# A change to a kernel

A Trainium2 kernel in Tile for eight cores. Each change is traced through the code before it is run; then its result is given, and at the end why.

## The inputs

From the reference program:

~~~python
kernel_name = 'mk_decoder_postln_d1_seqx_r4_3c0ffb'
~~~

The reference program's inputs, by name, type and shape, before any split over the cores:

~~~text
x: bfloat16 [16, 512, 256]
ctx_512: bfloat16 [16, 64, 128]
L0_attn_pre_norm_w: bfloat16 [256]
L0_attn_in_proj_w: bfloat16 [768, 256]
L0_attn_short_w: bfloat16 [768, 1, 3]
L0_attn_short_b: bfloat16 [768]
L0_attn_log_poles: bfloat16 [256, 16, 1]
L0_attn_residues: bfloat16 [256, 16]
L0_attn_D_skip: bfloat16 [256]
L0_attn_out_proj_w: bfloat16 [256, 256]
L0_attn_post_norm_w: bfloat16 [256]
L0_attn_l1_w: bfloat16 [672, 256]
L0_attn_l2_w: bfloat16 [672, 256]
L0_attn_l3_w: bfloat16 [256, 672]
L0_xattn_Wk: bfloat16 [256, 256]
L0_xattn_bk: bfloat16 [256]
L0_xattn_Wq: bfloat16 [256, 256]
L0_xattn_bq: bfloat16 [256]
L0_xattn_Wv: bfloat16 [256, 256]
L0_xattn_bv: bfloat16 [256]
L0_xattn_Wck: bfloat16 [128, 256]
L0_xattn_bck: bfloat16 [256]
L0_xattn_Wcq: bfloat16 [256, 256]
L0_xattn_bcq: bfloat16 [256]
L0_xattn_Wcv: bfloat16 [128, 256]
L0_xattn_bcv: bfloat16 [256]
L0_xattn_Wp: bfloat16 [256, 256]
L0_xattn_bp: bfloat16 [256]
L0_ffn_U1: bfloat16 [256, 64]
L0_ffn_V1: bfloat16 [64, 1024]
L0_ffn_b1: bfloat16 [1024]
L0_ffn_U2: bfloat16 [1024, 64]
L0_ffn_V2: bfloat16 [64, 256]
L0_ffn_b2: bfloat16 [256]
~~~

## The kernel

This version passes the check below. Parts that the changes do not touch are left out, as marked.

~~~python
from contextlib import ExitStack
import concourse.bass as bass
import concourse.tile as tile
from concourse import mybir
from concourse.libnrt import (
    PhysicalAddress,
    get_dma_mask_from_physical,
    logical_to_physical_core_id,
)
BF = mybir.dt.bfloat16
F32 = mybir.dt.float32
I32 = mybir.dt.int32
ACTF = mybir.ActivationFunctionType
ALU = mybir.AluOpType
AX = mybir.AxisListType
POOL = mybir.EngineType.Pool
BY = ((), (1, 3))
R_LO, R_HI = 1e-25, 1e25
def input_shard_spec():
    ax = ("core_a", "core_b", "hbm")
    return {"x": (ax, None, None), "ctx_512": (ax, None, None)}
class Kern:
    def __init__(self, tc, ins, outs):
        self.tc, self.nc, self.ins, self.outs = tc, tc.nc, ins, outs
        self.ev = 0
        self.forced = None
    def order(self, cur, prev):
        if prev is not None:
            self.tc.add_manual_dep(
                cur.ins,
                prev.ins.name,
                mybir.DependencyInfo(mybir.DependencyClass.NoSync, mybir.DependencyReason.DATA),
                reason="psum bank group order",
            )
    def mm(self, chain, out, lhsT, rhs, start, stop, **kw):
        i = self.nc.tensor.matmul(out, lhsT=lhsT, rhs=rhs, start=start, stop=stop, **kw)
        return self.link(chain, i)
    def link(self, chain, i):
        self.order(i, chain[0])
        if self.forced is not None:
            if self.forced[0] is not chain[0]:
                self.order(i, self.forced[0])
            self.forced[0] = i
        chain[0] = i
        return i
    def tr(self, chain, out, in_, ident):
        i = self.nc.tensor.transpose(out, in_, ident)
        return self.link(chain, i)
    def evict(self, out, in_, scale=None):
        nc = self.nc
        self.ev += 1
# ... lines 52 to 61 left out
def kernel(tc, ins, outs):
    nc = tc.nc
    K = Kern(tc, ins, outs)
    order, mm, tr, evict = K.order, K.mm, K.tr, K.evict
    out = outs[0]
    V, A, P = nc.vector, nc.scalar, nc.gpsimd
    L = "L0_attn_"
    X = "L0_xattn_"
    Fp = "L0_ffn_"
    with ExitStack() as es:
        cst = es.enter_context(tc.tile_pool(name="cst", bufs=1))
        wk = es.enter_context(tc.tile_pool(name="wk", bufs=2))
        dram = es.enter_context(tc.tile_pool(name="dram", bufs=1, space=bass.MemoryType.DRAM))
        ps = es.enter_context(tc.tile_pool(name="ps", bufs=4, space=bass.MemoryType.PSUM))
        def C(shape, dt, name):
            return cst.tile(shape, dt, name=name)
        es1 = ExitStack()
        p1 = es1.enter_context(tc.tile_pool(name="p1", bufs=1))
        def C1(shape, dt, name, tag=None):
            return p1.tile(shape, dt, name=name, tag=tag or name)
        ident = C([128, 128], BF, "ident")
        P.memset(ident[:], 1.0)
        P.affine_select(out=ident[:], in_=ident[:], pattern=[[-1, 128]], compare_op=ALU.is_equal,
                        fill=0.0, base=0, channel_multiplier=1)
# ... lines 86 to 102 left out
        def load_x(b):
            nc.sync.dma_start(out=xs[b][:], in_=ins["x"][b].rearrange("(j p) c -> p j c", p=128))
# ... lines 105 to 150 left out
        hmask = C([128, 8], F32, "hmask")
# ... lines 152 to 155 left out
        last = {}
        def rsqrt(dst, src, mul, eps, n):
            t = wk.tile([128, 4], F32, tag="rsq", name="rsq", bufs=4)
            last["rsq"] = V.tensor_scalar(t[:, :n], src, mul, eps, op0=ALU.mult, op1=ALU.add)
            return P.tensor_tensor(dst, t[:, :n], nhalf[:, :n], op=ALU.pow)
        ptv = ps.tile([128, 26], BF, tag="mm", name="ptv")
        ch = [None]
# ... lines 163 to 168 left out
        def sw(k, m):
            return vA[:, 6 * k + m : 6 * k + m + 1]
        def sb(m):
            return vA[:, 18 + m : 19 + m]
        xnT = C1([128, 2, 2, 514], BF, "xnT")
        V.memset(xnT[:, :, :, 0:2], 0.0)
        for b in range(2):
            rstd = wk.tile([128, 4], F32, tag="rstd", name="rstd", bufs=4)
            ss = wk.tile([128, 4], F32, tag="ss", name="ss", bufs=4)
            junk = wk.tile([128, 256], BF, tag="junk", name="junk")
            for j in range(4):
                if j < 2:
                    A.activation(junk[:], xs[b][:, j, :], ACTF.Square, accum_out=ss[:, j : j + 1])
                else:
                    st = wk.tile([128, 6], F32, tag="st", name="st", bufs=4)
                    mv = wk.tile([128, 2], F32, tag="mv1", name="mv", bufs=4)
                    V.bn_stats(st[:], xs[b][:, j, :])
                    V.bn_aggr(mv[:], st[:])
                    m2 = wk.tile([128, 1], F32, tag="m2", name="m2", bufs=4)
# ... lines 188 to 190 left out
            xn = wk.tile([128, 4, 256], BF, tag="xn", name="xn")
            for j in range(4):
                xlast = V.tensor_scalar(xn[:, j, :], xs[b][:, j, :], rstd[:, j : j + 1], None, op0=ALU.mult)
            pt = ps.tile([128, 2, 512], BF, tag="mm", name="pt")
# ... lines 195 to 203 left out
        for i, m in enumerate(taps):
            for k in range(3):
                V.tensor_scalar(diag[:, i, k, :], ident[:], sw(k, m), None, op0=ALU.mult)
            for k in range(2):
                pt = ps.tile([128, 384], F32, tag="mm", name="ptw")
# ... lines 209 to 211 left out
        for k in range(2):
            pt = ps.tile([128, 512], BF, tag="mm", name="ptw")
# ... lines 214 to 217 left out
        ptb = ps.tile([128, 24], BF, tag="mm", name="ptb")
        tr([None], ptb[:], vrB[:], ident[0:24, 0:24])
        vB = C([128, 24], F32, "vB")
# ... lines 221 to 242 left out
        HP = dram.tile([4, 64, 64], BF, name="HP")
# ... lines 244 to 250 left out
        W = {}
# ... lines 252 to 284 left out
        EC = C1([128, 32, 32], F32, "EC")
# ... lines 286 to 297 left out
        U = C1([128, 2, 32, 2, 16], BF, "U")
        def proj1(m, b):
            pz = ps.tile([128, 512], F32, tag="big" if m >= 2 else "mm", name="pz", bufs=2 if m >= 2 else 4)
            ch = [None]
            for k in range(2):
                mm(ch, pz[:], inT[:, k, 128 * m : 128 * m + 128], xnT[:, k, b, 2:514], k == 0, k == 1)
            return pz
        def proj3(i, b, tag, bufs):
            pz = ps.tile([128, 512], F32, tag=tag, name="pz", bufs=bufs)
            ch = [None]
            for k in range(2):
                for t in range(3):
                    mm(ch, pz[:], inT3[:, k, i, 128 * t : 128 * t + 128], xnT[:, k, b, t : t + 512],
                       k == 0 and t == 0, k == 1 and t == 2)
            return pz
        for b in range(2):
            for h in (1, 0):
                pz = proj3(h, b, "mm", 4)
                v = wk.tile([128, 512], BF, tag="v", name="v")
                alast = A.activation(v[:], pz[:], ACTF.Identity, bias=sb(4 + h))
                m = 2 + h
                a = wk.tile([128, 512], BF, tag="xv", name="a")
# ... lines 320 to 330 left out
        for b in range(2):
            for h in range(2):
# ... lines 333 to 335 left out
                for k in (1, 0):
                    s = 2 - k
                    tk = wk.tile([128, 512], BF, tag="tk", name="tk", bufs=4)
# ... lines 339 to 341 left out
        kcm = C([128, 2, 2, 4, 2, 64], BF, "kcm")
        Vc = C([128, 2, 8, 34], BF, "Vc")
        row0 = C([128, 256], BF, "row0")
        achain = [tlast]
        def actf(*args, **kw):
            i = A.activation(*args, **kw)
            order(i, achain[0])
            achain[0] = i
        kfs = []
        def mask_keys():
            for g in range(2):
                for i in range(8):
                    V.tensor_scalar(kcm[:, :, g, i // 2, i % 2, :], kfs[g][:], hmask[:, i : i + 1], None, op0=ALU.mult)
        def cross_kv():
            pt = ps.tile([128, 128], BF, tag="mm", name="ptw")
# ... lines 357 to 359 left out
            for g in range(2):
                pk = ps.tile([128, 2, 64], F32, tag="mm", name="pk")
                mm([None], pk[:].rearrange("p b t -> p (b t)"), W["Wck"][:, 128 * g : 128 * g + 128],
                   ctxT[:, :, 0, :], True, True)
                kf = wk.tile([128, 2, 64], BF, tag="kf", name="kf")
# ... lines 365 to 369 left out
            for b in range(2):
                pv = ps.tile([128, 8, 2, 16], F32, tag="mm", name="pvc")
# ... lines 372 to 379 left out
            pb = ps.tile([128, 256], F32, tag="mm", name="pb")
# ... lines 381 to 385 left out
        def table(func):
            actf(dummy[:], nhalf[:, 0:1], func)
        SB = C1([128, 32, 2, 16], BF, "SB")
        SBm = [C1([128, 32, 2, 16], BF, f"SBm{h}") for h in range(2)]
        for d0 in range(2):
            pS = ps.tile([128, 16, 32], F32, tag="mm", name="pS")
# ... lines 392 to 406 left out
        for h in range(2):
            pY = ps.tile([128, 32, 2, 16], F32, tag="big", name="pY", bufs=2)
# ... lines 409 to 415 left out
        pt = ps.tile([128, 2, 256], BF, tag="mm", name="ptw")
        ch = [None]
# ... lines 418 to 427 left out
        for b in range(2):
            ycs = []
            for h in range(2):
                yc = wk.tile([128, 512], F32, tag="yc", name="yc")
# ... lines 432 to 446 left out
        for i in range(2):
            t = C([128, 2, 672], BF, f"lT{i}")
            for k in range(2):
                pt = ps.tile([128, 672], BF, tag="mm", name="ptw")
# ... lines 451 to 456 left out
        at = es.enter_context(tc.tile_pool(name="at", bufs=2, reuse_waits="tile"))
        fin = C([128, 2, 4, 256], BF, "fin")
        every = C([128, 7, 2, 4, 256], BF, "every")
        Vaug = C([128, 2, 4, 16, 17], BF, "Vaug")
        P.memset(Vaug[:, :, :, :, 16:17], 1.0)
        def layer_norm(pr, dst, act=False, after=None):
            mv = wk.tile([128, 2, 2], F32, tag="mv", name="mv", bufs=4)
            for i in range(2):
                st = wk.tile([128, 6], F32, tag="st", name="st", bufs=4)
                order(V.bn_stats(st[:], pr[i][:]), after)
                V.bn_aggr(mv[:, i, :], st[:])
            rstd = wk.tile([128, 2], F32, tag="lrstd", name="lrstd", bufs=4)
            rl = rsqrt(rstd[:], mv[:, :, 1], 1.0, 1e-5, 2)
            if act:
                nm = wk.tile([128, 1], F32, tag="nm", name="nm", bufs=4)
                V.tensor_scalar(nm[:], mv[:, 1, 0:1], rstd[:, 1:2], -1.0, op0=ALU.mult, op1=ALU.mult)
                A.activation(dst[:, 1, :], pr[1][:], ACTF.Identity, scale=rstd[:, 1:2], bias=nm[:])
            for i in range(1 if act else 2):
                V.tensor_scalar(dst[:, i, :], pr[i][:], mv[:, i, 0:1], rstd[:, i : i + 1],
                                op0=ALU.subtract, op1=ALU.mult)
            return rl
        def half_transposed(t, src, hf):
            pt = ps.tile([128, 2, 256], BF, tag="mm", name="pt")
            ch = [None]
            for k in range(2):
                for i in range(2):
                    tr(ch, pt[:, k, 128 * i : 128 * i + 128], src[:, 2 * hf + i, 128 * k : 128 * k + 128], ident[:])
            d = t[:, :, 256 * hf : 256 * hf + 256]
            if hf:
                V.tensor_copy(d, pt[:])
            else:
                A.copy(d, pt[:])
        x1s = []
        Rs = [C([128, 2, 4, 4, 4], F32, f"R{b}") for b in range(2)]
        base = C([128, 1], F32, "base")
        P.memset(base[:], 2.718281828459045)
        onec = C([128, 1], BF, "onec")
        P.memset(onec[:], 1.0)
        att = {}
        flags = {}
        def check_range(b):
            r = Rs[b][:].rearrange("p a b c d -> p (a b c d)")
            c1 = wk.tile([128, 128], F32, tag="c1", name="c1", bufs=1)
            V.tensor_scalar(c1[:], r, R_HI, None, op0=ALU.is_le)
            c2 = wk.tile([128, 128], F32, tag="c2", name="c2", bufs=1)
            V.scalar_tensor_tensor(c2[:], r, R_LO, c1[:], op0=ALU.is_ge, op1=ALU.mult)
            cnt = wk.tile([128, 1], F32, tag="cnt", name="cnt")
            V.tensor_reduce(cnt[:], c2[:], axis=AX.X, op=ALU.add)
            cb = wk.tile([128, 1], BF, tag="cb", name="cb")
            V.tensor_copy(cb[:], cnt[:])
            pc = ps.tile([1, 1], F32, tag="mm", name="pc")
            mm([None], pc[:], cb[:], onec[:], True, True)
            fl = C([1, 1], I32, f"flag{b}")
            V.tensor_scalar(fl[:], pc[:], -1.0, 16384.0, op0=ALU.mult, op1=ALU.add)
            flags[b] = fl
        def safe_attention(b, tag):
            qT, cqT, ys, yc, yaT = att[b]
            xT = x1s[b][0]
            if tag == "ht":
                t = [at.tile([128, 8, 256], BF, tag="ht", name="fb") for _ in range(2)]
                bufs = [t[i][:, 4 * j : 4 * j + 4, :].rearrange("p a b -> p (a b)") for i in range(2) for j in range(2)]
            else:
                bufs = [at.tile([128, 1024], BF, tag="PT", name="fb", bufs=8)[:] for _ in range(4)]
# ... lines 520 to 522 left out
            m = wk.tile([128, 8], F32, tag="fm", name="fm", bufs=1)
            R = wk.tile([128, 8], F32, tag="fR", name="fR", bufs=1)
            for g in range(2):
                pq = ps.tile([128, 512], F32, tag="mm", name="fk")
# ... lines 527 to 530 left out
            def attend(q, k, v, n, dst, masked):
                pS = ps.tile([128, 512], F32, tag="mm", name="fS")
# ... lines 533 to 542 left out
                pt = ps.tile([128, 512], BF, tag="mm", name="fpt")
# ... lines 544 to 547 left out
                po = ps.tile([128, n, 17], F32, tag="mm", name="fpo")
# ... lines 549 to 576 left out
        def sum_transposed(b, both):
            qT, cqT, ys, yc, yaT = att[b]
            for hf in range(2):
                pt = ps.tile([128, 2, 256], BF, tag="mm", name="pya")
                ch = [None]
                for g in range(2):
                    for q in range(2):
                        qt = 2 * hf + q
                        tr(ch, pt[:, g, 128 * q : 128 * q + 128],
                           ys[:, qt, 8 * g : 8 * g + 8, :].rearrange("p h d -> p (h d)"), ident[:])
                split_evict(yaT[hf], pt, both)
        def guard(b, body):
            rv = nc.values_load(flags[b][0:1, 0:1], engines=mybir.ALL_ENGINES, min_val=0, max_val=16384)
            with tc.If(rv > 0, preferred_fallthrough_block=False):
                body()
        def split_evict(dst, src, b):
            V.tensor_copy(dst[:, 0, :], src[:, 0, :])
            if b:
                A.copy(dst[:, 1, :], src[:, 1, :])
            else:
                V.tensor_copy(dst[:, 1, :], src[:, 1, :])
        def mlp_stage(b):
            y = at.tile([128, 4, 256], BF, tag="y", name="y")
            sxy = at.tile([128, 4, 256], BF, tag="sxy", name="sxy")
            zm = wk.tile([128, 4, 256], BF, tag="xn", name="zm")
            zT = at.tile([128, 2, 512], BF, tag="aT", name="zT", bufs=2)
            for jp in range(2):
                sl = slice(2 * jp, 2 * jp + 2)
                po = ps.tile([128, 2, 256], F32, tag="big" if b else "mm", name="pob", bufs=2 if b else 4)
# ... lines 606 to 611 left out
                junk = wk.tile([128, 256], BF, tag="junk", name="junk")
                ss = wk.tile([128, 4], F32, tag="ss", name="ss", bufs=4)
                for i in range(2):
                    A.activation(junk[:], po[:, i, :], ACTF.Square, accum_out=ss[:, i : i + 1])
                rstd = wk.tile([128, 4], F32, tag="rstd", name="rstd", bufs=4)
# ... lines 617 to 626 left out
            gm = at.tile([112, 6, 512], BF, tag="gm", name="gm", bufs=2)
            for f in range(6):
                p12 = []
                for i in range(2):
                    pl = ps.tile([112, 512], F32, tag="mm", name="pl")
# ... lines 632 to 635 left out
                ge = at.tile([112, 512], BF, tag="ge", name="ge")
                actf(ge[:], p12[0][:], ACTF.Gelu_apprx_tanh)
                V.tensor_tensor(gm[:, f, :], p12[1][:], ge[:], op=ALU.mult)
                if f in BY[b]:
                    yield
            if b == 1:
                table(ACTF.Exp)
            yield
            x1 = C([128, 4, 256], BF, f"x1_{b}")
            x1r = C([128, 4, 256], BF, f"x1r_{b}")
            x1T = at.tile([128, 2, 512], BF, tag="aT", name="x1T", bufs=2)
            x1s.append((x1T, x1r, x1))
            for jp in range(2):
                if jp == 1 and b:
                    yield
                pr = []
                if b == 0:
                    prw = ps.tile([128, 2, 512], F32, tag="big", name="prb", bufs=2)
                for i in range(2):
                    j = 2 * jp + i
                    if b == 0:
                        pr.append(prw[:, i, 0:256])
                    else:
                        pr.append(ps.tile([128, 256], F32, tag="mm", name="prm"))
                    ch = [None]
                    for f in range(6):
                        mm(ch, pr[i][:], gm[:, f, 128 * j : 128 * j + 128], l3T[:, f, :], f == 0, False)
                    mm(ch, pr[i][:], ident[:], sxy[:, j, :], False, True)
                layer_norm(pr, x1[:, 2 * jp : 2 * jp + 2, :], act=True)
                if b == 0:
                    continue
                half_transposed(x1T, x1, jp)
            if b == 0:
                for jp in range(2):
                    yield
                    half_transposed(x1T, x1, jp)
            yield
        def attn_stage(b):
            xT = x1s[b][0]
            qT = at.tile([128, 2, 512], BF, tag="qT", name="qT")
            cqT = at.tile([128, 2, 512], BF, tag="cqT", name="cqT")
            km = [at.tile([128, 8, 512], BF, tag="km", name="km", bufs=3) for _ in range(2)]
            for g in range(2):
                if g:
                    yield
                def proj(nm):
                    pq = ps.tile([128, 512], F32, tag="mm", name="pq")
                    ch = [None]
                    for k in range(2):
                        mm(ch, pq[:], W[nm][:, k, 128 * g : 128 * g + 128], xT[:, k, :], k == 0, k == 1)
                    return pq
                pq = proj("Wk")
                kk = at.tile([128, 512], BF, tag="kk", name="kk")
                V.tensor_scalar(kk[:], pq[:], vB[:, 6 + g : 7 + g], None, op0=ALU.add)
                pq = proj("Wq")
                if b == 0 and g == 0:
                    actf(qT[:, g, :], pq[:], ACTF.Identity, bias=vB[:, 4 + g : 5 + g])
                else:
                    V.tensor_scalar(qT[:, g, :], pq[:], vB[:, 4 + g : 5 + g], None, op0=ALU.add)
                for i in range(8):
                    klast = V.tensor_scalar(km[g][:, i, :], kk[:], hmask[:, i : i + 1], None, op0=ALU.mult)
                pq = proj("Wcq")
                order(V.tensor_scalar(cqT[:, g, :], pq[:], vB[:, 8 + g : 9 + g], None, op0=ALU.add), klast)
            for jp in range(2):
                pv = ps.tile([128, 2, 256], F32, tag="mm", name="pvv")
                ch = [None]
                for i in range(2):
                    j = 2 * jp + i
                    for k in range(2):
                        mm(ch, pv[:, i, :], xT[:, k, 128 * j : 128 * j + 128], W["Wv"][:, k, :], k == 0, k == 1)
                V.tensor_copy(Vaug[:, b, 2 * jp : 2 * jp + 2, :, 0:16],
                              pv[:].rearrange("p i (h d) -> p i h d", d=16))
            x1r, x1 = x1s[b][1:]
            for jp in range(2):
                V.tensor_tensor(x1r[:, 2 * jp : 2 * jp + 2, :], x1[:, 2 * jp : 2 * jp + 2, :],
                                row0[:].unsqueeze(1).broadcast_to([128, 2, 256]), op=ALU.add)
            ys = at.tile([128, 4, 16, 16], BF, tag="ys", name="ys")
            yc = at.tile([128, 4, 16, 16], BF, tag="ycr", name="ycr")
            yield
            def normalise(po, dst, hq):
                R = Rs[b][:, int(dst is yc), hq]
                V.reciprocal(R, po[:, :, :, 16])
                V.tensor_tensor(dst[:, :, 4 * hq : 4 * hq + 4, :], po[:, :, :, 0:16],
                                R.unsqueeze(3).broadcast_to([128, 4, 4, 16]), op=ALU.mult)
                if dst is yc:
                    hs = slice(4 * hq, 4 * hq + 4)
                    V.tensor_tensor(ys[:, :, hs, :], ys[:, :, hs, :], yc[:, :, hs, :], op=ALU.add)
            pts = {}
            pos = {}
            def exp_unit(hq, pieces, key):
                S = ps.tile([128, 1024], F32, tag="big", name="S", bufs=2)
                ch = [None]
                for (h, kt, off, n) in pieces:
                    mm(ch, S[:, off : off + n], km[hq // 2][:, h % 8, 128 * kt : 128 * kt + 128],
                       qT[:, hq // 2, 128 * kt : 512], True, True)
                PT = at.tile([128, 1024], BF, tag="PT", name="PT", bufs=8)
                actf(PT[:], S[:], ACTF.Exp, scale=0.25)
                for (h, kt, off, n) in pieces:
                    pts[h, kt] = (PT, off)
                if key == "B":
                    for o in (0, 512):
                        v = PT[:, o : o + 512].rearrange("p (a t) -> p a t", t=128)[:, 0:4:3, :]
                        P.affine_select(out=v, in_=v, pattern=[[0, 2], [1, 128]],
                                        compare_op=ALU.is_ge, fill=0.0, base=0, channel_multiplier=-1)
                else:
                    n = 2 if key == "A" else 4
                    v = PT[:].rearrange("p (a t) -> p a t", a=n)[:, :, 0:128]
                    last["sel"] = P.affine_select(out=v, in_=v, pattern=[[0, n], [1, 128]],
                                    compare_op=ALU.is_ge, fill=0.0, base=0, channel_multiplier=-1)
            def unit_a(hq, p):
                h0, h1 = 4 * hq + 2 * p, 4 * hq + 2 * p + 1
                exp_unit(hq, [(h0, 0, 0, 512), (h1, 0, 512, 512)], "A")
            def unit_b(hq, p):
                h0, h1 = 4 * hq + 2 * p, 4 * hq + 2 * p + 1
                exp_unit(hq, [(h0, 1, 0, 384), (h0, 3, 384, 128), (h1, 1, 512, 384), (h1, 3, 896, 128)], "B")
            def unit_c(hq):
                exp_unit(hq, [(4 * hq + i, 2, 256 * i, 256) for i in range(4)], "C")
            def unit_x(hq):
                S = ps.tile([128, 1024], F32, tag="big", name="S", bufs=2)
                ch = [None]
                for p in range(2):
                    j = (2 * hq + p) % 4
                    mm(ch, S[:, 512 * p : 512 * p + 512], kcm[:, b, hq // 2, j].rearrange("p e t -> p (e t)"),
                       cqT[:, hq // 2, :], True, True)
                PT = at.tile([128, 1024], BF, tag="PT", name="PT", bufs=8)
                actf(PT[:], S[:], ACTF.Exp, scale=0.25)
                pts["x", hq] = PT
            def pv_pair(hq, p):
                if p == 0:
                    pos[hq] = (ps.tile([128, 4, 4, 17], F32, tag="mm", name="po"), [None])
                po, ch = pos[hq]
                for i in (2 * p, 2 * p + 1):
                    h = 4 * hq + i
                    for qt in range(4):
                        for kt in range(qt + 1):
                            PT, off = pts[h, kt]
                            o = off + 128 * (qt - kt)
                            mm(ch, po[:, qt, i, :], PT[:, o : o + 128], Vaug[:, b, kt, h, :], kt == 0, kt == qt)
                if p == 1:
                    normalise(po, ys, hq)
            def pv_x(hq):
                PT = pts["x", hq]
                po = ps.tile([128, 4, 4, 17], F32, tag="mm", name="po")
                ch = [None]
                for p in range(2):
                    for qt in range(4):
                        mm(ch, po[:, qt, 2 * p : 2 * p + 2, :], PT[:, 512 * p + 128 * qt : 512 * p + 128 * qt + 128],
                           Vc[:, b, 2 * hq + p, :], True, True)
                normalise(po, yc, hq)
            for hq in range(4):
                unit_c(hq)
                if hq:
                    pv_pair(hq - 1, 1)
                unit_a(hq, 0)
                if hq:
                    pv_x(hq - 1)
                unit_b(hq, 0)
                yield
                unit_a(hq, 1)
                unit_b(hq, 1)
                pv_pair(hq, 0)
                unit_x(hq)
                yield
            pv_pair(3, 1)
            pv_x(3)
            yield
            yaT = [at.tile([128, 2, 256], BF, tag="yaT", name="yaT", bufs=2) for _ in range(2)]
            att[b] = (qT, cqT, ys, yc, yaT)
            sum_transposed(b, b)
            check_range(b)
            yield yaT
# ... lines 807 to 809 left out
        def tail_half(b, yaT, hf, keep=None, act=None):
            keep = {} if keep is None else keep
            def held(shape, name):
                if name not in keep:
                    keep[name] = at.tile(shape, BF, tag=name, name=name)
                return keep[name]
            act = b == 1 if act is None else act
            x1r = x1s[b][1]
            ts = slice(2 * hf, 2 * hf + 2)
            x2 = held([128, 2, 256], "x2")
            x2r = held([128, 2, 256], "x2r")
            pr = [ps.tile([128, 256], F32, tag="mm", name="pr") for _ in range(2)]
            for i in range(2):
                ch = [None]
                j = 2 * hf + i
                mm(ch, pr[i][:], ident[:], x1r[:, j, :], True, False)
                for k in range(2):
                    mm(ch, pr[i][:], yaT[hf][:, k, 128 * i : 128 * i + 128], W["Wp"][:, k, :], False, k == 1)
            layer_norm(pr, x2, act=act, after=last["rsq"] if hf else None)
            yield
            xT = at.tile([128, 2, 256], BF, tag="x2T", name="x2T")
            pt = ps.tile([128, 2, 256], BF, tag="mm", name="pt")
            ch = [None]
            for k in range(2):
                for i in range(2):
                    tr(ch, pt[:, k, 128 * i : 128 * i + 128], x2[:, i, 128 * k : 128 * k + 128], ident[:])
            split_evict(xT, pt, b)
            pp = ps.tile([64, 256], F32, tag="mm", name="pp")
            ch = [None]
            for k in range(2):
                mm(ch, pp[:], U1[:, k, :], xT[:, k, :], k == 0, k == 1)
            tk = slice(256 * hf, 256 * hf + 256)
            V.tensor_copy(pT[b][0:64, tk], pp[:])
            V.tensor_tensor(x2r[:], x2[:], b2B[:].unsqueeze(1).broadcast_to([128, 2, 256]), op=ALU.add)
            yield
            ht = held([128, 8, 256], "ht")
            for u in range(2):
                ph = ps.tile([128, 4, 256], F32, tag="big", name="ph", bufs=2)
                ch = [None]
                for i in range(4):
                    f = 4 * u + i
                    mm(ch, ph[:, i, :], V1[:, 128 * f : 128 * f + 128], pT[b][:, tk], True, True)
                actf(ht[:, 4 * u : 4 * u + 4, :], ph[:], ACTF.Gelu_apprx_tanh)
            yield
            pq = ps.tile([64, 256], F32, tag="mm", name="pqq")
            ch = [None]
            for f in range(8):
                mm(ch, pq[:], U2[:, f, :], ht[:, f, :], f == 0, f == 7)
            qq = at.tile([64, 256], BF, tag="qq", name="qq")
            V.tensor_copy(qq[:], pq[:])
            pr = [ps.tile([128, 256], F32, tag="mm", name="pr") for _ in range(2)]
            for i in range(2):
                ch = [None]
                mm(ch, pr[i][:], ident[:], x2r[:, i, :], True, False)
                mm(ch, pr[i][:], qq[:, 128 * i : 128 * i + 128], V2[:], False, True)
            layer_norm(pr, fin[:, b, ts, :], act=b == 1)
            yield
        def exchange(slot, b, t0, t1, cc):
            recv = cc.sems[slot]
            for arm in tc.SwitchCoreId([POOL], n=128):
                rank = arm.logical % 8
                if rank == 0:
                    if slot == 0:
                        cc.wait_entry_barrier(synchronizes=[])
                    cc.wait_inc(recv, 3 * 16 + 4 * 8, acquire=[every[:, :, b, t0:t1]])
                    continue
                dst = logical_to_physical_core_id(arm.logical - rank, arm.node_id_4, trn_type="TRN2")
                pa = PhysicalAddress.from_phys(dst)
                mask = get_dma_mask_from_physical(int(arm) % 128, dst)
                cc.remote_dma(every[:, rank - 1, b, t0:t1].rearrange("p j c -> p (j c)"),
                              fin[:, b, t0:t1].rearrange("p j c -> p (j c)"),
                              remote_sem=recv, pid=pa.pnc, routing_id=pa.rid, dma_engine_mask=mask)
            ov = out.rearrange("(r b) (j p) c -> b r p j c", r=8, b=2, p=128)
            nc.sync.dma_start(out=ov[b, 0][:, t0:t1], in_=fin[:, b, t0:t1])
            for r in range(1, 8):
                nc.sync.dma_start(out=ov[b, r][:, t0:t1], in_=every[:, r - 1, b, t0:t1])
        zr = iter(range(7))
        def clear():
            r = next(zr)
            order(P.memset(every[:, r].rearrange("p b j c -> p (b j c)").bitcast(F32), 0.0), last["sel"])
        def run(g, n):
            r = None
            for _ in range(n):
                r = next(g)
            return r
        l3T = C([112, 6, 256], BF, "l3T")
        def l3_weights():
            for f0 in range(2):
                pt = ps.tile([112, 3, 256], BF, tag="mm", name="ptw")
                ch = [None]
                for f in range(3):
                    for m in range(2):
                        tr(ch, pt[:, f, 128 * m : 128 * m + 128],
                           w3[:, m, 112 * (3 * f0 + f) : 112 * (3 * f0 + f) + 112], ident[:])
                actf(l3T[:, 3 * f0 : 3 * f0 + 3, :], pt[:], ACTF.Copy)
        m0, m1 = mlp_stage(0), mlp_stage(1)
# ... lines 906 to 908 left out
        cross_kv()
        run(m1, 1)
        K.forced = [None]
        run(m0, 1)
        run(m1, 1)
        run(m0, 1)
        run(m1, 1)
        run(m0, 1)
        run(m1, 1)
        K.forced = None
        a0, a1 = attn_stage(0), attn_stage(1)
        run(a0, 1)
        mask_keys()
        run(a0, 2)
        run(m1, 1)
        run(a0, 1)
        run(m1, 1)
        run(a0, 1)
        clear()
        run(a0, 1)
        clear()
        run(a1, 1)
        run(a0, 1)
        clear()
        run(a1, 1)
        run(a0, 1)
        clear()
        run(a0, 2)
        clear()
        run(a0, 1)
        run(a1, 1)
        ya0 = run(a0, 1)
        clear()
        run(a1, 1)
        keep0 = [{}, {}]
        t0 = [tail_half(0, ya0, hf, keep0[hf]) for hf in range(2)]
        run(t0[0], 1)
        run(t0[1], 1)
        run(a1, 2)
        clear()
        run(t0[0], 1)
        run(t0[1], 1)
        run(a1, 1)
        def again0():
            safe_attention(0, "ht")
            for hf in range(2):
                run(tail_half(0, ya0, hf, keep0[hf]), 2)
        guard(0, again0)
        table(ACTF.Gelu_apprx_tanh)
        run(t0[0], 1)
        run(t0[1], 1)
        table(ACTF.Exp)
        run(a1, 1)
        run(t0[0], 1)
        run(a1, 1)
        run(t0[1], 1)
        run(a1, 1)
        table(ACTF.Gelu_apprx_tanh)
        run(a1, 1)
        with tc.collective(replica_groups=[list(range(8))], shared_outs=[every[:]], sems=3) as cc:
            exchange(0, 0, 0, 4, cc)
            ya1 = run(a1, 1)
            guard(1, lambda: safe_attention(1, "PT"))
            t1 = [tail_half(1, ya1, hf) for hf in range(2)]
            run(t1[0], 1)
            run(t1[1], 1)
# ... lines 975 to 983 left out
~~~

## The check

Each version is built for the chip and then run in the instruction-level simulator with its race detector on. The run must end, and the outputs must be finite and agree with the reference within bounds. A version can fail by a data race, a semaphore race, a deadlock, NaN or inf, wrong values, a read of memory that it has not written, or a refusal by the build. The simulator fills memory that was never written with NaN and refuses most reads of bytes that still belong to an earlier tile. Tile gives a tile its slot at its first write; tiles of one tag take their slots in the order in which the code first writes them, while other ready work may be reordered; a deadlock over slots is found when the kernel is built.

## Change 1, to the kernel above

~~~diff
--- before.py
+++ after.py
@@ -16,6 +16,7 @@
 POOL = mybir.EngineType.Pool
 BY = ((), (1, 3))
 R_LO, R_HI = 1e-25, 1e25
+RATE = (0.55, 0.5)
 def input_shard_spec():
     ax = ("core_a", "core_b", "hbm")
     return {"x": (ax, None, None), "ctx_512": (ax, None, None)}
@@ -475,14 +476,14 @@
                 V.tensor_scalar(dst[:, i, :], pr[i][:], mv[:, i, 0:1], rstd[:, i : i + 1],
                                 op0=ALU.subtract, op1=ALU.mult)
             return rl
-        def half_transposed(t, src, hf):
+        def half_transposed(t, src, hf, pool=False):
             pt = ps.tile([128, 2, 256], BF, tag="mm", name="pt")
             ch = [None]
             for k in range(2):
                 for i in range(2):
                     tr(ch, pt[:, k, 128 * i : 128 * i + 128], src[:, 2 * hf + i, 128 * k : 128 * k + 128], ident[:])
             d = t[:, :, 256 * hf : 256 * hf + 256]
-            if hf:
+            if hf or pool:
                 V.tensor_copy(d, pt[:])
             else:
                 A.copy(d, pt[:])
@@ -646,8 +647,6 @@
             x1T = at.tile([128, 2, 512], BF, tag="aT", name="x1T", bufs=2)
             x1s.append((x1T, x1r, x1))
             for jp in range(2):
-                if jp == 1 and b:
-                    yield
                 pr = []
                 if b == 0:
                     prw = ps.tile([128, 2, 512], F32, tag="big", name="prb", bufs=2)
@@ -660,43 +659,55 @@
                     ch = [None]
                     for f in range(6):
                         mm(ch, pr[i][:], gm[:, f, 128 * j : 128 * j + 128], l3T[:, f, :], f == 0, False)
+                        if b and f == 2:
+                            yield (0.40, 0)
                     mm(ch, pr[i][:], ident[:], sxy[:, j, :], False, True)
-                layer_norm(pr, x1[:, 2 * jp : 2 * jp + 2, :], act=True)
+                    if b and i == 0:
+                        yield (0.53, 0)
+                layer_norm(pr, x1[:, 2 * jp : 2 * jp + 2, :], act=b == 0)
+                if b:
+                    yield (0.53, 3 * jp)
+            for jp in range(2):
                 if b == 0:
-                    continue
-                half_transposed(x1T, x1, jp)
-            if b == 0:
-                for jp in range(2):
                     yield
-                    half_transposed(x1T, x1, jp)
+                half_transposed(x1T, x1, jp, pool=b)
+                if b:
+                    yield (0.3, 2 * jp)
             yield
-        def attn_stage(b):
-            xT = x1s[b][0]
-            qT = at.tile([128, 2, 512], BF, tag="qT", name="qT")
-            cqT = at.tile([128, 2, 512], BF, tag="cqT", name="cqT")
-            km = [at.tile([128, 8, 512], BF, tag="km", name="km", bufs=3) for _ in range(2)]
-            for g in range(2):
-                if g:
-                    yield
-                def proj(nm):
-                    pq = ps.tile([128, 512], F32, tag="mm", name="pq")
-                    ch = [None]
-                    for k in range(2):
-                        mm(ch, pq[:], W[nm][:, k, 128 * g : 128 * g + 128], xT[:, k, :], k == 0, k == 1)
-                    return pq
-                pq = proj("Wk")
+        class Attn:
+            def __init__(self, b):
+                self.b = b
+                self.qT = at.tile([128, 2, 512], BF, tag="qT", name="qT")
+                self.cqT = at.tile([128, 2, 512], BF, tag="cqT", name="cqT")
+                self.km = [at.tile([128, 8, 512], BF, tag="km", name="km", bufs=3) for _ in range(2)]
+                self.ys = at.tile([128, 4, 16, 16], BF, tag="ys", name="ys")
+                self.yc = at.tile([128, 4, 16, 16], BF, tag="ycr", name="ycr")
+                self.pts, self.pos = {}, {}
+                self.done = 0
+            def proj_q(self, nm, g):
+                pq = ps.tile([128, 512], F32, tag="mm", name="pq")
+                ch = [None]
+                for k in range(2):
+                    mm(ch, pq[:], W[nm][:, k, 128 * g : 128 * g + 128], x1s[self.b][0][:, k, :], k == 0, k == 1)
+                return pq
+            def step_k(self, g):
+                pq = self.proj_q("Wk", g)
                 kk = at.tile([128, 512], BF, tag="kk", name="kk")
                 V.tensor_scalar(kk[:], pq[:], vB[:, 6 + g : 7 + g], None, op0=ALU.add)
-                pq = proj("Wq")
-                if b == 0 and g == 0:
-                    actf(qT[:, g, :], pq[:], ACTF.Identity, bias=vB[:, 4 + g : 5 + g])
+                self.kk = kk
+            def step_q(self, g):
+                pq = self.proj_q("Wq", g)
+                if self.b == 0 and g == 0:
+                    actf(self.qT[:, g, :], pq[:], ACTF.Identity, bias=vB[:, 4 + g : 5 + g])
                 else:
-                    V.tensor_scalar(qT[:, g, :], pq[:], vB[:, 4 + g : 5 + g], None, op0=ALU.add)
+                    V.tensor_scalar(self.qT[:, g, :], pq[:], vB[:, 4 + g : 5 + g], None, op0=ALU.add)
                 for i in range(8):
-                    klast = V.tensor_scalar(km[g][:, i, :], kk[:], hmask[:, i : i + 1], None, op0=ALU.mult)
-                pq = proj("Wcq")
-                order(V.tensor_scalar(cqT[:, g, :], pq[:], vB[:, 8 + g : 9 + g], None, op0=ALU.add), klast)
-            for jp in range(2):
+                    V.tensor_scalar(self.km[g][:, i, :], self.kk[:], hmask[:, i : i + 1], None, op0=ALU.mult)
+            def step_c(self, g):
+                pq = self.proj_q("Wcq", g)
+                V.tensor_scalar(self.cqT[:, g, :], pq[:], vB[:, 8 + g : 9 + g], None, op0=ALU.add)
+            def step_v(self, jp):
+                b, xT = self.b, x1s[self.b][0]
                 pv = ps.tile([128, 2, 256], F32, tag="mm", name="pvv")
                 ch = [None]
                 for i in range(2):
@@ -705,33 +716,35 @@
                         mm(ch, pv[:, i, :], xT[:, k, 128 * j : 128 * j + 128], W["Wv"][:, k, :], k == 0, k == 1)
                 V.tensor_copy(Vaug[:, b, 2 * jp : 2 * jp + 2, :, 0:16],
                               pv[:].rearrange("p i (h d) -> p i h d", d=16))
-            x1r, x1 = x1s[b][1:]
-            for jp in range(2):
+                x1r, x1 = x1s[b][1:]
                 V.tensor_tensor(x1r[:, 2 * jp : 2 * jp + 2, :], x1[:, 2 * jp : 2 * jp + 2, :],
                                 row0[:].unsqueeze(1).broadcast_to([128, 2, 256]), op=ALU.add)
-            ys = at.tile([128, 4, 16, 16], BF, tag="ys", name="ys")
-            yc = at.tile([128, 4, 16, 16], BF, tag="ycr", name="ycr")
-            yield
-            def normalise(po, dst, hq):
-                R = Rs[b][:, int(dst is yc), hq]
+            def proj(self):
+                order_ = ((self.step_k, 0), (self.step_q, 0), (self.step_c, 0), (self.step_v, 0), (self.step_v, 1),
+                          (self.step_k, 1), (self.step_q, 1), (self.step_c, 1))
+                for f, a in order_:
+                    f(a)
+                    self.done += 1
+                    yield (0.53, 0)
+            def normalise(self, po, dst, hq):
+                ys, yc = self.ys, self.yc
+                R = Rs[self.b][:, int(dst is yc), hq]
                 V.reciprocal(R, po[:, :, :, 16])
                 V.tensor_tensor(dst[:, :, 4 * hq : 4 * hq + 4, :], po[:, :, :, 0:16],
                                 R.unsqueeze(3).broadcast_to([128, 4, 4, 16]), op=ALU.mult)
                 if dst is yc:
                     hs = slice(4 * hq, 4 * hq + 4)
                     V.tensor_tensor(ys[:, :, hs, :], ys[:, :, hs, :], yc[:, :, hs, :], op=ALU.add)
-            pts = {}
-            pos = {}
-            def exp_unit(hq, pieces, key):
+            def exp_unit(self, hq, pieces, key):
                 S = ps.tile([128, 1024], F32, tag="big", name="S", bufs=2)
                 ch = [None]
                 for (h, kt, off, n) in pieces:
-                    mm(ch, S[:, off : off + n], km[hq // 2][:, h % 8, 128 * kt : 128 * kt + 128],
-                       qT[:, hq // 2, 128 * kt : 512], True, True)
+                    mm(ch, S[:, off : off + n], self.km[hq // 2][:, h % 8, 128 * kt : 128 * kt + 128],
+                       self.qT[:, hq // 2, 128 * kt : 512], True, True)
                 PT = at.tile([128, 1024], BF, tag="PT", name="PT", bufs=8)
                 actf(PT[:], S[:], ACTF.Exp, scale=0.25)
                 for (h, kt, off, n) in pieces:
-                    pts[h, kt] = (PT, off)
+                    self.pts[h, kt] = (PT, off)
                 if key == "B":
                     for o in (0, 512):
                         v = PT[:, o : o + 512].rearrange("p (a t) -> p a t", t=128)[:, 0:4:3, :]
@@ -740,70 +753,101 @@
                 else:
                     n = 2 if key == "A" else 4
                     v = PT[:].rearrange("p (a t) -> p a t", a=n)[:, :, 0:128]
-                    last["sel"] = P.affine_select(out=v, in_=v, pattern=[[0, n], [1, 128]],
+                    P.affine_select(out=v, in_=v, pattern=[[0, n], [1, 128]],
                                     compare_op=ALU.is_ge, fill=0.0, base=0, channel_multiplier=-1)
-            def unit_a(hq, p):
-                h0, h1 = 4 * hq + 2 * p, 4 * hq + 2 * p + 1
-                exp_unit(hq, [(h0, 0, 0, 512), (h1, 0, 512, 512)], "A")
-            def unit_b(hq, p):
-                h0, h1 = 4 * hq + 2 * p, 4 * hq + 2 * p + 1
-                exp_unit(hq, [(h0, 1, 0, 384), (h0, 3, 384, 128), (h1, 1, 512, 384), (h1, 3, 896, 128)], "B")
-            def unit_c(hq):
-                exp_unit(hq, [(4 * hq + i, 2, 256 * i, 256) for i in range(4)], "C")
-            def unit_x(hq):
-                S = ps.tile([128, 1024], F32, tag="big", name="S", bufs=2)
-                ch = [None]
-                for p in range(2):
-                    j = (2 * hq + p) % 4
-                    mm(ch, S[:, 512 * p : 512 * p + 512], kcm[:, b, hq // 2, j].rearrange("p e t -> p (e t)"),
-                       cqT[:, hq // 2, :], True, True)
-                PT = at.tile([128, 1024], BF, tag="PT", name="PT", bufs=8)
-                actf(PT[:], S[:], ACTF.Exp, scale=0.25)
-                pts["x", hq] = PT
-            def pv_pair(hq, p):
-                if p == 0:
-                    pos[hq] = (ps.tile([128, 4, 4, 17], F32, tag="mm", name="po"), [None])
-                po, ch = pos[hq]
-                for i in (2 * p, 2 * p + 1):
-                    h = 4 * hq + i
-                    for qt in range(4):
-                        for kt in range(qt + 1):
-                            PT, off = pts[h, kt]
-                            o = off + 128 * (qt - kt)
-                            mm(ch, po[:, qt, i, :], PT[:, o : o + 128], Vaug[:, b, kt, h, :], kt == 0, kt == qt)
-                if p == 1:
-                    normalise(po, ys, hq)
-            def pv_x(hq):
-                PT = pts["x", hq]
+            def unit(self, u):
+                hq, k = divmod(u, 6)
+                if k == 0:
+                    self.exp_unit(hq, [(4 * hq + i, 2, 256 * i, 256) for i in range(4)], "C")
+                elif k == 5:
+                    S = ps.tile([128, 1024], F32, tag="big", name="S", bufs=2)
+                    ch = [None]
+                    for p in range(2):
+                        j = (2 * hq + p) % 4
+                        mm(ch, S[:, 512 * p : 512 * p + 512], kcm[:, self.b, hq // 2, j].rearrange("p e t -> p (e t)"),
+                           self.cqT[:, hq // 2, :], True, True)
+                    PT = at.tile([128, 1024], BF, tag="PT", name="PT", bufs=8)
+                    actf(PT[:], S[:], ACTF.Exp, scale=0.25)
+                    self.pts["x", hq] = PT
+                else:
+                    h0 = 4 * hq + 2 * ((k - 1) // 2)
+                    h1 = h0 + 1
+                    if k % 2:
+                        self.exp_unit(hq, [(h0, 0, 0, 512), (h1, 0, 512, 512)], "A")
+                    else:
+                        self.exp_unit(hq, [(h0, 1, 0, 384), (h0, 3, 384, 128), (h1, 1, 512, 384), (h1, 3, 896, 128)], "B")
+            def pv_head(self, h):
+                hq, i = divmod(h, 4)
+                if i == 0:
+                    self.pos[hq] = (ps.tile([128, 4, 4, 17], F32, tag="mm", name="po"), [None])
+                po, ch = self.pos[hq]
+                for qt in range(4):
+                    for kt in range(qt + 1):
+                        PT, off = self.pts[h, kt]
+                        o = off + 128 * (qt - kt)
+                        mm(ch, po[:, qt, i, :], PT[:, o : o + 128], Vaug[:, self.b, kt, h, :], kt == 0, kt == qt)
+                if i == 3:
+                    self.normalise(po, self.ys, hq)
+            def pv_x(self, hq):
+                PT = self.pts["x", hq]
                 po = ps.tile([128, 4, 4, 17], F32, tag="mm", name="po")
                 ch = [None]
                 for p in range(2):
                     for qt in range(4):
                         mm(ch, po[:, qt, 2 * p : 2 * p + 2, :], PT[:, 512 * p + 128 * qt : 512 * p + 128 * qt + 128],
-                           Vc[:, b, 2 * hq + p, :], True, True)
-                normalise(po, yc, hq)
-            for hq in range(4):
-                unit_c(hq)
-                if hq:
-                    pv_pair(hq - 1, 1)
-                unit_a(hq, 0)
-                if hq:
-                    pv_x(hq - 1)
-                unit_b(hq, 0)
-                yield
-                unit_a(hq, 1)
-                unit_b(hq, 1)
-                pv_pair(hq, 0)
-                unit_x(hq)
-                yield
-            pv_pair(3, 1)
-            pv_x(3)
-            yield
-            yaT = [at.tile([128, 2, 256], BF, tag="yaT", name="yaT", bufs=2) for _ in range(2)]
-            att[b] = (qT, cqT, ys, yc, yaT)
-            sum_transposed(b, b)
-            check_range(b)
-            yield yaT
+                           Vc[:, self.b, 2 * hq + p, :], True, True)
+                self.normalise(po, self.yc, hq)
+            def finish(self):
+                b = self.b
+                yaT = [at.tile([128, 2, 256], BF, tag="yaT", name="yaT", bufs=2) for _ in range(2)]
+                att[b] = (self.qT, self.cqT, self.ys, self.yc, yaT)
+                sum_transposed(b, b)
+                check_range(b)
+                return yaT
+        class Driver:
+            def __init__(self):
+                self.n, self.budget, self.pv, self.bg = 0, 0.0, [], []
+            def add(self, gen, lag=0):
+                self.bg.append([gen, self.n + lag])
+            def step(self, ent):
+                r = next(ent[0], None)
+                if r is None:
+                    self.bg.remove(ent)
+                    return 0.0
+                ent[1] = self.n + r[1]
+                return r[0]
+            def fill(self, rate):
+                self.budget = min(self.budget + rate, 1.0)
+                while self.budget > 0:
+                    if self.pv and self.pv[0][0] <= self.n:
+                        _, cost, fn = self.pv.pop(0)
+                        fn()
+                        self.budget -= cost
+                        continue
+                    ent = next((e for e in self.bg if e[1] <= self.n), None)
+                    if ent is None:
+                        break
+                    self.budget -= self.step(ent)
+            def need(self, a, k):
+                while a.done < k:
+                    self.budget -= self.step(self.bg[0])
+            def unit(self, a, u, rate):
+                hq, k = divmod(u, 6)
+                self.need(a, (2, 2, 2, 2, 2, 3)[k] if hq < 2 else (7, 7, 7, 7, 7, 8)[k])
+                if hq == 0 and k == 5:
+                    self.need(a, 5)
+                a.unit(u)
+                self.n += 1
+                q = self.pv.append
+                if k in (2, 4):
+                    for i in (k - 2, k - 1):
+                        q((self.n + 2, 0.27, lambda h=4 * hq + i: a.pv_head(h)))
+                elif k == 5:
+                    q((self.n + 2, 0.21, lambda: a.pv_x(hq)))
+                self.fill(rate)
+            def drain(self):
+                while self.pv:
+                    self.pv.pop(0)[2]()
         pT = [C([65, 512], BF, f"pT{b}") for b in range(2)]
         for b in range(2):
             P.memset(pT[b][64:65, :], 1.0)
@@ -826,7 +870,7 @@
                 for k in range(2):
                     mm(ch, pr[i][:], yaT[hf][:, k, 128 * i : 128 * i + 128], W["Wp"][:, k, :], False, k == 1)
             layer_norm(pr, x2, act=act, after=last["rsq"] if hf else None)
-            yield
+            yield (0.8, 4)
             xT = at.tile([128, 2, 256], BF, tag="x2T", name="x2T")
             pt = ps.tile([128, 2, 256], BF, tag="mm", name="pt")
             ch = [None]
@@ -841,7 +885,7 @@
             tk = slice(256 * hf, 256 * hf + 256)
             V.tensor_copy(pT[b][0:64, tk], pp[:])
             V.tensor_tensor(x2r[:], x2[:], b2B[:].unsqueeze(1).broadcast_to([128, 2, 256]), op=ALU.add)
-            yield
+            yield (0.6, 99)
             ht = held([128, 8, 256], "ht")
             for u in range(2):
                 ph = ps.tile([128, 4, 256], F32, tag="big", name="ph", bufs=2)
@@ -886,7 +930,7 @@
         zr = iter(range(7))
         def clear():
             r = next(zr)
-            order(P.memset(every[:, r].rearrange("p b j c -> p (b j c)").bitcast(F32), 0.0), last["sel"])
+            P.memset(every[:, r].rearrange("p b j c -> p (b j c)").bitcast(F32), 0.0)
         def run(g, n):
             r = None
             for _ in range(n):
@@ -916,58 +960,66 @@
         run(m0, 1)
         run(m1, 1)
         K.forced = None
-        a0, a1 = attn_stage(0), attn_stage(1)
-        run(a0, 1)
+        def first(gen, n):
+            for _ in range(n):
+                r = next(gen, None)
+                if r is None:
+                    return
+                yield r
+        for _ in range(7):
+            clear()
+        K.forced = [None]
+        D = Driver()
+        a0 = Attn(0)
+        D.add(a0.proj())
+        D.need(a0, 2)
+        D.unit(a0, 0, 0.0)
         mask_keys()
-        run(a0, 2)
-        run(m1, 1)
-        run(a0, 1)
-        run(m1, 1)
-        run(a0, 1)
-        clear()
-        run(a0, 1)
-        clear()
-        run(a1, 1)
-        run(a0, 1)
-        clear()
-        run(a1, 1)
-        run(a0, 1)
-        clear()
-        run(a0, 2)
-        clear()
-        run(a0, 1)
-        run(a1, 1)
-        ya0 = run(a0, 1)
-        clear()
-        run(a1, 1)
-        keep0 = [{}, {}]
-        t0 = [tail_half(0, ya0, hf, keep0[hf]) for hf in range(2)]
-        run(t0[0], 1)
-        run(t0[1], 1)
-        run(a1, 2)
-        clear()
-        run(t0[0], 1)
-        run(t0[1], 1)
-        run(a1, 1)
+        D.add(m1)
+        for u in range(1, 24):
+            if u == 16:
+                a1 = Attn(1)
+                D.need(a0, 8)
+                D.add(a1.proj())
+            D.unit(a0, u, RATE[0])
+        yas = {}
+        def end0():
+            yas[0] = a0.finish()
+            keep0 = [{}, {}]
+            yas["keep"] = keep0
+            yas["t"] = [tail_half(0, yas[0], hf, keep0[hf]) for hf in range(2)]
+            for t in yas["t"]:
+                D.add(first(t, 2), 3)
+        D.pv.append((D.n + 4, 0.6, end0))
+        for u in range(15):
+            D.unit(a1, u, RATE[1])
+        while D.bg:
+            D.step(D.bg[0])
+        t0, keep0 = yas["t"], yas["keep"]
         def again0():
             safe_attention(0, "ht")
             for hf in range(2):
-                run(tail_half(0, ya0, hf, keep0[hf]), 2)
+                run(tail_half(0, yas[0], hf, keep0[hf]), 2)
+        K.forced = None
         guard(0, again0)
         table(ACTF.Gelu_apprx_tanh)
         run(t0[0], 1)
         run(t0[1], 1)
         table(ACTF.Exp)
-        run(a1, 1)
+        D.unit(a1, 15, RATE[1])
+        D.unit(a1, 16, RATE[1])
+        D.unit(a1, 17, RATE[1])
         run(t0[0], 1)
-        run(a1, 1)
+        D.unit(a1, 18, RATE[1])
+        D.unit(a1, 19, RATE[1])
         run(t0[1], 1)
-        run(a1, 1)
+        for u in range(20, 24):
+            D.unit(a1, u, RATE[1])
+        D.drain()
         table(ACTF.Gelu_apprx_tanh)
-        run(a1, 1)
         with tc.collective(replica_groups=[list(range(8))], shared_outs=[every[:]], sems=3) as cc:
             exchange(0, 0, 0, 4, cc)
-            ya1 = run(a1, 1)
+            ya1 = a1.finish()
             guard(1, lambda: safe_attention(1, "PT"))
             t1 = [tail_half(1, ya1, hf) for hf in range(2)]
             run(t1[0], 1)
~~~

### Trace

1. The hunks in order.
- `RATE` is a new pair of Python floats.
- `half_transposed` gains `pool`, which only selects `V.tensor_copy` for the `pt` eviction.
- `mlp_stage(1)` gets yields inside its matmul groups (tag "mm" tiles `prm`) and before and after the `x1T` writes (tag "aT").
- `attn_stage` becomes class `Attn`, with separate steps for K, Q, cross Q and V (tags "mm", "kk", "km", `Vaug`, `x1r`), `unit`, `pv_head`, `pv_x` and `finish`.
- `Driver` is new: a unit counter `n`, a budget, a FIFO `pv` and a list `bg` of generators.
- `tail_half` yields carry tuples.
- `clear()` loses its order on `last["sel"]`, and all seven clears move ahead of the attention.
- The main sequence is driven by `D.unit`, with `K.forced = [None]` around it.

2. `half_transposed(..., pool=b)`: despite the name, the copy is on V, which may read PSUM, and it writes bf16 to SBUF. Both halves copy the same shape. Nothing is illegal here.

3. Does `m1` resume at the right place? Formerly `m1` took two more resumptions after the `K.forced = None` line: to the `jp == 1` yield and to the final one. It therefore stands at the bare `yield` after `table(ACTF.Exp)`. The next `next(m1)` appends `x1s[1]` and reaches `yield (0.40, 0)`. Every later yield for b=1 is a tuple until the last bare one, which `step` treats as the end. No work follows that one, so the protocol is sound.

4. PSUM slots of "mm" (4): a suspended `m1` holds at most two `prm` tiles. One open `po` spans four heads, and one transient tile (`pq`, `pvv`, `pt`) needs the fourth slot. The transient is evicted by V without a later matmul, so forced PE order makes no cycle among these.

5. PT slots (8): the ninth PT is unit 8's. Unit 0's PT is last read by `pv_head(3)`. Whether that head comes before unit 8 depends on the budget, run next.

6. The driver, first trips. `need(a0, 2)` runs `step_k(0)` and `step_q(0)`: done=2, budget −1.06. `D.unit(a0, 0, 0.0)`: n=1, budget unchanged.
- Unit 1: n=2, −0.51.
- Unit 2: n=3, heads 0 and 1 are queued for n+2=5. Budget 0.04, so `step_c(0)` runs, done=3, −0.49.
- Unit 3: n=4, budget 0.06. The head is not ready (5>4). `step_v(0)` runs, done=4, −0.47.
- Unit 4: n=5, heads 2 and 3 queued for 7. Budget 0.08, and `self.pv[0][0] <= self.n` holds (5<=5), so `pv_head(0)` runs, leaving −0.19.

7. Is everything `pv_head(0)` reads written? Its `pts` entries exist: kt=2 from unit 0, kt=0 from unit 1, kt=1 and 3 from unit 2. Its moving operand is `Vaug[:, self.b, kt, h, :]` with `for kt in range(qt + 1)` and qt up to 3, so kt reaches 2 and 3. Columns 0:16 of those are written by `V.tensor_copy(Vaug[:, b, 2 * jp : 2 * jp + 2, :, 0:16]` with jp=1, which is `step_v(1)`, the fifth step. Only four steps have been taken.

8. Could the guard close it? `if hq == 0 and k == 5: self.need(a, 5)` is at unit 5, one unit after head 0 was traced. For unit 4, `need` asks for `(2, 2, 2, 2, 2, 3)[4]`, which is 2. The only other printed write to `Vaug` is `P.memset(Vaug[:, :, :, :, 16:17], 1.0)`, column 16 alone. `Vaug` is a `cst` tile with bufs=1, written nowhere else in the printed lines. The copy from `step_v(1)` is traced later, so any dependency makes the copy wait for the read, not the reverse. Under `K.forced`, the matmuls that feed that copy also follow head 0 on PE. The read of unwritten bytes is certain on every schedule.

9. Step 5 resumed. Unit 5: `step_v(1)`, then −0.17. Unit 6: heads 1 and 2. Unit 7 (n=8): head 3 and `pv_x(0)`, budget −0.09. Unit 8 then finds unit 0's PT fully read, so there is no slot cycle there.

10. Middle trips. Units 8, 9 and 11 run `step_k(1)`, `step_q(1)` and `step_c(1)`: done=8. Unit 13 removes `a0.proj` and starts `m1`. Units 14 and 15 finish its jp=0. At u=16, `a1.proj()` joins `bg` behind `m1`. Units 17, 19, 20 and 21 take the jp=1 pieces. At unit 21 (n=22), `yield (0.53, 3 * jp)` sets the entry to 25.

11. Can `a1.proj` overtake `m1` then? Unit 22 runs head 12, budget about 0. By unit 23 (n=24) head 13 has also run, budget about 0.28. The next heads wait for 25 and `m1` for 25, so `next((e for e in self.bg if e[1] <= self.n), None)` picks `a1.proj`. `step_k(0)` multiplies by `x1s[1][0]`, whose `half_transposed` copies have not been traced at all. This is a second read before any write.

12. Early clears: `every` is memset by P, and the remote DMAs of slot 0 come after the collective starts. `cc.wait_entry_barrier` remains in `exchange`. Moving the clears earlier only widens that distance.

13. The `safe_attention`, `attend` and `cross_kv` bodies are partly left out; nothing above rests on them. `Attn` keeps the `att[b]` tuple that they use.

14. Weighing: steps 7 and 11 give two reads ahead of their writers, both fixed by the Python order of tracing rather than by timing. Neither is a race, since the late writer is ordered after the read. In the simulator the unwritten `Vaug` columns would hold NaN. In the other read, `x1T` has no first write to give it a slot, which the builder might report in its own way. The forecast is a failure by reading memory that was never written, with NaN as the nearest alternative.

Verdict before the run: it reads memory that it has not written, or goes out of bounds (chance of passing: 3 in 100).

### Result

The version read memory that it had not written, or went out of bounds.

~~~text
concourse.bass_interp.WorkerFailure: Worker process crashed during simulation: 1 (exit code 1), 2 (exit code 1), 3 (exit code 1), 4 (exit code 1), 5 (exit code 1), 6 (exit code 1), 7 (exit code 1), 8 (exit code 1)
Worker 1 raised RuntimeError: Attempt to read data for sbuf tensor Vaug_796 (id: 125) accessed memory that's partially uninitialized
(The other workers' errors are in this exception's `raised`, and on stderr.)
~~~

## Trying a fix

Step 7 found it: Vaug_796 is the printed Vaug, "partially uninitialized" because `pv_head(0)` precedes `step_v(1)`. Moving the need of 5 to unit 4 cures it. Step 11's overtaking gets a readiness gate, and late `pv` entries are bounded so that eight PT slots suffice.

~~~diff
--- before.py
+++ after.py
@@ -489,4 +489,5 @@
                 A.copy(d, pt[:])
         x1s = []
+        ready = set()
         Rs = [C([128, 2, 4, 4, 4], F32, f"R{b}") for b in range(2)]
         base = C([128, 1], F32, "base")
@@ -674,4 +675,5 @@
                 if b:
                     yield (0.3, 2 * jp)
+            ready.add(b)
             yield
         class Attn:
@@ -723,4 +725,6 @@
                 order_ = ((self.step_k, 0), (self.step_q, 0), (self.step_c, 0), (self.step_v, 0), (self.step_v, 1),
                           (self.step_k, 1), (self.step_q, 1), (self.step_c, 1))
+                while self.b not in ready:
+                    yield (0.0, 1)
                 for f, a in order_:
                     f(a)
@@ -833,7 +837,11 @@
                     self.budget -= self.step(self.bg[0])
             def unit(self, a, u, rate):
+                while self.pv and self.pv[0][0] < self.n:
+                    _, cost, fn = self.pv.pop(0)
+                    fn()
+                    self.budget -= cost
                 hq, k = divmod(u, 6)
                 self.need(a, (2, 2, 2, 2, 2, 3)[k] if hq < 2 else (7, 7, 7, 7, 7, 8)[k])
-                if hq == 0 and k == 5:
+                if hq == 0 and k == 4:
                     self.need(a, 5)
                 a.unit(u)
~~~

All five early steps now precede the first head of either batch, and `a1.proj` yields until both `x1T` halves are written. Recounting gives heads 0 to 3 of the second batch before its unit 8, so a PT slot is free. `end0` is traced before its results are used. The remaining risk is an unprinted line or a slot wait around the open `po`, the two `prm` tiles and the guard; a pass is more likely than not. Chance of passing: 77 in 100.

The patched version passed the check.

The run confirms that the patch cures the `Vaug` read and, on a simulator only, not on a chip, that the whole schedule is accepted. Moving the need to `k == 4` takes up `step_v(1)` one unit sooner. The gate also closes step 11's overtaking, at the price of holding `a1.proj` behind `m1`. The bound on `pv` adds order between heads and units; no run shows that eight PT slots needed it, and no hunk was tested alone.

## Why change 1 failed

The rule comes from the code and the message: where the read is traced before its write, the dependency holds the copy back, and no wait makes the data arrive. The earlier kernel was protected because `attn_stage` wrote both halves of `Vaug` ahead of any `pv_pair`. A chip would multiply stale SBUF bytes into batch 0's values (not run); `check_range` inspects only reciprocals of column 16 and would not notice.

The trace in hindsight. The forecast was right. Steps 6 to 8 decided it, and their budgets recount. Step 1 is loose where it says that `tail_half` yields carry tuples, since only the first two of its four do.

Step 11's second fault recounts too: at n=24 `m1` waits for 25, so `a1.proj` would read `x1T` unwritten. The first run stopped earlier, so that read was never met. In the patched version `ready` keeps `a1.proj` back until both halves of `x1T` are written.

The result settles which read is met first. It also answers step 14's doubt about the builder: the crash came during simulation, so the build had not refused the `x1T` read. What the simulator would have said of that read stays open.

To carry over. When a fixed emission order becomes a budget-driven scheduler, run the counters by hand and check that each consumer's prerequisite is traced before the earliest fill that can release the consumer, and that a generator deferred by a lag cannot be overtaken by one reading its output.
